# A change to a kernel

A Trainium2 kernel in raw Bass. Each change is traced through the code before it is run; then its result is given, and at the end why.

## The inputs

The reference program's inputs, by name, type and shape:

~~~text
x: float32 [32, 256, 256]
ctx_1024: float32 [32, 256, 256]
itok_BxS2_4_31999: int32 [32, 256]
ctxb_2048x64: float32 [32, 256, 64]
L0_xattn_A: float32 [64, 64]
L0_xattn_Bmat: float32 [256, 64]
L0_xattn_Cmat: float32 [64, 256]
L0_xattn_W_in: float32 [256, 256]
L0_xattn_b_in: float32 [256]
L0_xattn_W_qkv: float32 [768, 256]
L0_xattn_b_qkv: float32 [768]
L0_xattn_W_o: float32 [256, 256]
L0_xattn_b_o: float32 [256]
L0_xattn_W_prog: float32 [256, 64]
L0_xattn_b_prog: float32 [256]
L0_xattn_g1: float32 [256]
L0_xattn_beta1: float32 [256]
L0_xattn_g2: float32 [256]
L0_xattn_beta2: float32 [256]
~~~

## The kernel

This version passes the check below. Parts that the changes do not touch are left out, as marked.

~~~python
from contextlib import ExitStack
import concourse.bass as bass
from concourse import mybir
F32 = mybir.dt.float32
F32R = mybir.dt.float32r
ALU = mybir.AluOpType
ACT = mybir.ActivationFunctionType
AX = mybir.AxisListType
P = 128
EPS = 1e-5
def xattn_seq_kernel(nc, x, ctx_in, itok, probs, A, Bmat, Cmat, W_in, b_in, W_qkv, b_qkv, W_o, b_o,
                     W_prog, b_prog, g1, beta1, g2, beta2, out):
    B, T, H = x.shape
    S = A.shape[0]
    PR = probs.shape[2]
    HD = 32
    NH = H // HD
    NG = H // P
    NJ = P // HD
    NC = T // P
    SCALE = float(HD) ** -0.5
    TQ = P // B
    BS = 16
    TO = T // 4
    GB = 4
    NK = TO // BS
    assert 2 * S == P and NK * 2 * GB == B and NK % 2 == 0
    stack = ExitStack()
    with stack:
        def sb(name, shape, dt=F32):
            return stack.enter_context(nc.sbuf_tensor(name, shape, dt))
        def sem(name):
            return stack.enter_context(nc.semaphore(name))
        def sem2(name):
            return [sem(f"{name}{i}") for i in range(2)]
        ident = sb("ident", [P, P])
        sel_head = sb("sel_head", [P, NH], F32R)
        ones_hd = sb("ones_hd", [P, HD])
        minus_half = sb("minus_half", [P, 4])
        count_start = sb("count_start", [1, 5])
        wT = sb("wT", [P, NG, 3 * H])
        woT = sb("woT", [P, NG, H])
        wu_raw = sb("wu_raw", [P, NG, S])
        wu = sb("wu", [P, NG, S])
# ... lines 45 to 50 left out
        bqk = sb("bqk", [P, 4])
# ... lines 52 to 63 left out
        rstd1 = sb("rstd1", [P, 2, 4])
        xn = sb("xn", [P, 2, NC, H])
        cn = sb("cn", [P, 2, NC, H])
        xnT = sb("xnT", [P, NG, T])
        cnT = sb("cnT", [P, NG, T])
        qk32 = sb("qk32", [P, 2, NG, T])
        qk_hi = sb("qk_hi", [P, 2, NG, T], F32R)
        qk_lo = sb("qk_lo", [P, 2, NG, T], F32R)
        q_stack = [sb(f"q_stack{i}", [P, NJ, NG, T], F32R) for i in range(2)]
        k_stack = [sb(f"k_stack{i}", [P, NJ, NG, T], F32R) for i in range(2)]
        v_sb = sb("v_sb", [P, 2, NC, H])
        neg_max = sb("neg_max", [P, NC, NH])
        neg_maxT = sb("neg_maxT", [P, T], F32R)
        probs_exp = [sb(f"probs_exp{i}", [P, NC, NH, T]) for i in range(1)]
        rsum = sb("rsum", [P, NG, T])
        oT = rsum
        x1 = sb("x1", [P, NC, H])
        stat2 = sb("stat2", [P, 2, 6])
        mv2 = sb("mv2", [P, 2, 2])
        nmean2 = sb("nmean2", [P, 2])
        rstd2 = sb("rstd2", [P, 2])
        xn2 = sb("xn2", [P, NC, H])
        xn2T = sb("xn2T", [P, NG, T])
        mod_b = sb("mod_b", [P, 2, H])
        resid = sb("resid", [P, B, NC, H])
        spare = iter(range(3, B))
        def in_resid(rows, a, width):
            return resid[0:rows, next(spare)].rearrange("p c h -> p (c h)")[:, 0:a * width]\
                .rearrange("p (a w) -> p a w", a=a)
# ... lines 93 to 105 left out
        unit = [stack.enter_context(nc.psum_tensor(f"unit{i}", [P, NJ, T], F32)) for i in range(2)]
        bank = [stack.enter_context(nc.psum_tensor(f"bank{i}", [P, 2, T], F32)) for i in range(4)]
        bank_x, bank_c, bank_o, bank_sum = bank
        mod_dram = nc.dram_tensor("mod_scratch", [B, H], F32).ap()
# ... lines 110 to 112 left out
        consts_pool = sem("consts_pool")
        consts_dve = sem("consts_dve")
# ... lines 115 to 124 left out
        cT_done = sem("cT_done")
        q_psum = sem("q_psum")
        k_psum = sem("k_psum")
        v_psum = sem("v_psum")
        q_done = sem("q_done")
        k_done = sem("k_done")
        v_done = sem("v_done")
        q_split = sem("q_split")
        k_split = sem("k_split")
        stack_in = sem2("stack_in")
        score_psum = sem("score_psum")
        max_done = sem("max_done")
        maxT_psum = sem("maxT_psum")
        maxT_done = sem("maxT_done")
        logit_psum = sem("logit_psum")
        exp_done = sem("exp_done")
        pv_psum = sem("pv_psum")
        rsum_done = sem("rsum_done")
        oT_done = sem("oT_done")
        y_psum = sem("y_psum")
        x1_done = sem("x1_done")
        stats2_done = sem("stats2_done")
        norm2_done = sem("norm2_done")
        resid_done = sem("resid_done")
        x2T_psum = sem("x2T_psum")
        x2T_done = sem("x2T_done")
        u_psum = sem("u_psum")
        u_done = sem("u_done")
# ... lines 153 to 166 left out
        def wait(eng, s, value):
            if isinstance(value, int) and value <= 0:
                return
            eng.wait_ge(s, value)
        def wait_apart(eng, s, value):
            if isinstance(value, int) and value <= 0:
                return
            eng.wait_ge(s, value)
            if not isinstance(value, int):
                eng.nop(nofuse=True)
        def slots(eng, one_slot):
            for s in range(-4, 3):
                one_slot(s, s // 2, s % 2)
            with eng.Fori(1, B // 2 - 3) as i:
                one_slot(2 * i + 1, i, 1)
                one_slot(2 * i + 2, i + 1, 0)
            for s in range(B - 5, B + 1):
                one_slot(s, s // 2, s % 2)
        def has(s, lead):
            return not isinstance(s, int) or 0 <= s + lead < B
        block = stack.enter_context(nc.Block())
        @block.sync
        def _(sp):
# ... lines 190 to 207 left out
            def load_xc(b, parity):
                wait_apart(sp, norm1_done, b - 1)
                wait_apart(sp, resid_pre, b - 1)
                sp.dma_start(x_in[:, parity], x[b].rearrange("(c p) h -> p c h", p=P)
                             if isinstance(b, int) else
                             x[bass.ds(b, 1)].rearrange("a (c p) h -> p (a c) h", p=P)).then_inc(xc_in[parity], 16)
                sp.dma_start(c_in[:, parity], ctx_in[b].rearrange("(c p) h -> p c h", p=P)
                             if isinstance(b, int) else
                             ctx_in[bass.ds(b, 1)].rearrange("a (c p) h -> p (a c) h", p=P)).then_inc(xc_in[parity], 16)
            sp.dma_start(prob_in, probs.rearrange("b (k t) s -> (b k) (t s)", k=TQ)).then_inc(probs_in, 16)
            for dst, src in loads:
                sp.dma_start(dst, src, allow_slow_non_contiguous=True).then_inc(weights_in, 16)
            def one_slot(s, pair, parity):
                other = 1 - parity
                if has(s, 4):
                    load_xc(s + 4, parity)
                if isinstance(s, int) and s == 0:
                    sp.wait_ge(set_e, 12)
                    sp.dma_start(mod_dram, mod_rows[:]).then_inc(mod_out, 16)
                    sp.wait_ge(mod_out, 16)
                if has(s, -1):
                    wait_apart(sp, resid_done, s - 2)
                    sp.dma_start(mod_b[:, other, :],
                                 (mod_dram[s - 1:s] if isinstance(s, int) else mod_dram[bass.ds(s - 1, 1)])
                                 .broadcast_to([P, H])).then_inc(mod_in[other], 16)
                if has(s, 1):
                    wait_apart(sp, logit_psum, 4 * s)
                    for n, (ready, dst) in enumerate(((q_split, q_stack), (k_split, k_stack))):
                        wait_apart(sp, ready, s + 2)
                        for r in range(4):
                            lo = (r % 2) if n == 0 else (r // 2)
                            src = (qk_lo if lo else qk_hi)[:, n].bitcast(F32).rearrange("p g t -> p (g t)")
                            sp.dma_start(dst[other][HD * r:HD * r + HD].bitcast(F32)
                                         .rearrange("p j g t -> p j (g t)"), src).then_inc(stack_in[other], 16)
            slots(sp, one_slot)
            for c in range(T // TO):
                with sp.Fori(0, NK) as k:
                    for g in range(2):
                        wait_apart(sp, out_done[g], NK * c + k + 2)
                        sp.dma_start(out[bass.ds(2 * GB * k + GB * g, GB), TO * c:TO * c + TO].rearrange("b t h -> t b h"),
                                     out_tile[g][TO * (c % 2):TO * (c % 2) + TO]).then_inc(stored[g], 16)
            for g in range(2):
                sp.wait_ge(stored[g], 16 * (B // (2 * GB) * (T // TO) + 1))
        @block.gpsimd
        def _(pool):
            pool.memset(ident[:], 0.0).then_inc(consts_pool, 1)
            pool.memset(sel_batch[:], 1.0 / T).then_inc(consts_pool, 1)
            pool.wait_ge(consts_pool, 2)
            pool.affine_select(out=ident[:], in_=ident[:], compare_op=ALU.not_equal, fill=1.0, base=0,
                               pattern=[[-1, P]], channel_multiplier=1).then_inc(consts_pool, 1)
            pool.affine_select(out=sel_batch[:], in_=sel_batch[:], compare_op=ALU.is_ge, fill=0.0, base=0,
                               pattern=[[-TQ, B]], channel_multiplier=1).then_inc(consts_pool, 1)
            pool.wait_ge(consts_pool, 4)
            pool.affine_select(out=sel_batch[:], in_=sel_batch[:], compare_op=ALU.is_ge, fill=0.0, base=TQ - 1,
                               pattern=[[TQ, B]], channel_multiplier=-1).then_inc(consts_pool, 1)
            pool.wait_ge(consts_pool, 5)
            pool.wait_ge(consts_dve, 2)
            pool.wait_ge(set_e, 13)
            def one_slot(s, pair, parity):
                other = 1 - parity
                if has(s, 1):
                    if has(s, 0):
                        wait(pool, stack_in[parity], 128 * (pair + 1))
                    for n, (ready, split) in enumerate(((q_done, q_split), (k_done, k_split))):
                        wait(pool, ready, s + 2)
                        pool.tensor_tensor(qk_lo[:, n], qk32[:, n], qk_hi[:, n].bitcast(F32), ALU.subtract)\
                            .then_inc(split, 1)
                if has(s, 3):
                    wait(pool, stats1_done, s + 4)
                    pool.tensor_tensor(rstd1[:, other], rstd1[:, other], minus_half[:], ALU.pow)\
                        .then_inc(pool_pow1, 1)
                    wait(pool, pool_pow1, s + 4)
                    wait(pool, xT_psum, s + 2)
                    wait_apart(pool, cT_psum, s + 2)
                    for n, (src, dst) in enumerate(((x_in, xn), (c_in, cn))):
                        for c in range(NC):
                            m = 2 * n + c
                            last = pool.tensor_scalar(dst[:, other, c], src[:, other, c],
                                                      nmean1[:, other, m:m + 1], rstd1[:, other, m:m + 1],
                                                      ALU.add, ALU.mult)
                    last.then_inc(norm1_done, 1)
                    for c in range(NC):
                        dst = resid[:, s + 3, c] if isinstance(s, int) else resid[:, bass.ds(s + 3, 1), c]
                        a = x_in[:, other, c]
                        bb = bo[:]
                        if not isinstance(s, int):
                            a = a.unsqueeze(1)
                            bb = bb.unsqueeze(1)
                        last = pool.tensor_tensor(dst, a, bb, ALU.add)
                    last.then_inc(resid_pre, 1)
                if has(s, -1):
                    wait(pool, stats2_done, s)
                    pool.tensor_tensor(rstd2[:], rstd2[:], minus_half[:, 0:2], ALU.pow).then_inc(pool_pow2, 1)
                    wait(pool, pool_pow2, s)
                    wait_apart(pool, x2T_psum, s - 1)
                    for c in range(NC):
                        last = pool.tensor_scalar(xn2[:, c], x1[:, c], nmean2[:, c:c + 1], rstd2[:, c:c + 1],
                                                  ALU.add, ALU.mult)
                    last.then_inc(norm2_done, 1)
                if has(s, -1):
                    wait(pool, mod_in[other], 16 * (pair + parity))
                    for c in range(NC):
                        dst = resid[:, s - 1, c] if isinstance(s, int) else resid[:, bass.ds(s - 1, 1), c]
                        a, bb = x1[:, c], mod_b[:, other]
                        if not isinstance(s, int):
                            a, bb = a.unsqueeze(1), bb.unsqueeze(1)
                        last = pool.tensor_tensor(dst, a, bb, ALU.add)
                    last.then_inc(resid_done, 1)
            slots(pool, one_slot)
            def load_u(k, h):
                wait_apart(pool, z_ready, BS * (k - 1) + 1)
                pool.tensor_copy(ring[S:P, BS * h:BS * h + BS, :], yu[S:P, bass.ds(BS * k, BS), :]).then_inc(u_loaded, 1)
            pool.wait_ge(resid_done, B)
            pool.wait_ge(cT_psum, B)
            pool.wait_ge(u_done, B)
            load_u(0, 0)
            load_u(1, 1)
            with pool.Fori(1, T // (2 * BS)) as i:
                for h in range(2):
                    load_u(2 * i + h, h)
        @block.scalar
        def _(act):
            act.wait_ge(set_e, 13)
            def copy_v(s, pair, parity):
                if has(s, 1):
                    wait(act, v_psum, s + 2)
                    wait(act, pv_psum, s)
                    act.activation(v_sb[:, 1 - parity], bank_c[:], ACT.Identity).then_inc(v_done, 1)
            def one_slot(s, pair, parity):
                other = 1 - parity
                if has(s, 1):
                    wait(act, xT_psum, s + 2)
                    wait(act, q_psum, s + 1)
                    act.activation(xnT[:], bank_x[:], ACT.Identity).then_inc(xT_done, 1)
                    wait(act, cT_psum, s + 2)
                    wait(act, v_psum, s + 1)
                    act.activation(cnT[:], bank_c[:], ACT.Identity).then_inc(cT_done, 1)
                    for n, (ready, split, done, bnk) in enumerate(((q_psum, q_split, q_done, bank_x),
                                                                   (k_psum, k_split, k_done, bank_c))):
                        wait(act, ready, s + 2)
                        wait(act, split, s + 1)
                        if has(s, 0):
                            wait(act, stack_in[parity], 128 * (pair + 1))
                        for dst in (qk32, qk_hi):
                            for g in range(NG):
                                last = act.activation(dst[:, n, g], bnk[:, g], ACT.Identity,
                                                      bias=bqk[:, 2 * n + g:2 * n + g + 1])
                        last.then_inc(done, 1)
                if has(s, 0):
                    for n in range(4):
                        g, c = divmod(n, 2)
                        wait(act, logit_psum, 4 * s + n + 1)
                        if n == 0:
                            wait(act, pv_psum, s)
                        act.activation(probs_exp[0][:, c, NJ * g:NJ * g + NJ], unit[n % 2][:], ACT.Exp,
                                       scale=SCALE).then_inc(exp_done, 1)
                        if n == 0:
                            copy_v(s, pair, parity)
                else:
                    copy_v(s, pair, parity)
                if has(s, -1):
                    wait(act, x2T_psum, s)
                    wait(act, u_psum, s - 1)
                    act.activation(xn2T[:], bank_x[:], ACT.Identity).then_inc(x2T_done, 1)
                    wait(act, u_psum, s)
                    dst = yu[S:P, :, s - 1:s] if isinstance(s, int) else yu[S:P, :, bass.ds(s - 1, 1)]
                    act.activation(dst, bank_c[S:P, 0, :].unsqueeze(2), ACT.Identity,
                                   bias=bu[S:P, :]).then_inc(u_done, 1)
            slots(act, one_slot)
            act.wait_ge(x2T_done, B)
            act.wait_ge(u_psum, B)
            act.activation(xn2T[0:1, 0, 0:1], xn2T[0:1, 0, 0:1], ACT.Silu)
            with act.Fori(0, T // (2 * BS)) as i:
                for h in range(2):
                    act.wait_ge(ring_free, 2 * i + h + 1)
                    for j in range(BS):
                        act.wait_ge(z_ready, 2 * BS * i + BS * h + j + 1)
                        act.activation(ring[0:S, BS * h + j, :], bank[j % 2][0:S, 0, 0:B], ACT.Silu)\
                            .then_inc(y_ready, 1)
        @block.vector
        def _(dve):
            dve.memset(ones_hd[:], 1.0).then_inc(consts_dve, 1)
            dve.memset(minus_half[:], -0.5)
            dve.memset(rsum[:], 0.0).then_inc(consts_dve, 1)
            for g in range(2):
                dve.memset(count_start[:, 2 * g:2 * g + 1], 0.0).then_inc(out_done[g], 1)
                dve.memset(count_start[:, 2 * g + 1:2 * g + 2], 0.0).then_inc(stored[g], 16)
            dve.memset(count_start[:, 4:5], 0.0).then_inc(ring_free, 2)
            dve.wait_ge(consts_dve, 2)
            dve.tensor_copy(neg_maxT[:], rsum[:, 0]).then_inc(consts_dve, 1)
            dve.wait_ge(consts_pool, 3)
            dve.tensor_copy(sel_head[:], ident[:, 0:NH]).then_inc(consts_dve, 1)
            dve.wait_ge(probs_in, 16)
            dve.tensor_reduce(prob_part[:], prob_in.rearrange("p (t s) -> p s t", s=PR), AX.X, ALU.add)\
                .then_inc(consts_dve, 1)
            dve.wait_ge(weights_in, 16 * 21)
            for r in range(6):
                dve.wait_ge(set_t, r // 2 + 1)
                src = (unit[0], unit[1], bank_x)[r // 2]
                flat = (src[:].rearrange("p a b -> p (a b)"))[:, 256 * (r % 2):256 * (r % 2) + 256]
                flat = flat.rearrange("p (k c) -> p k c", k=NG)
                dst = wT[:, :, P * r:P * r + P]
                if r < 4:
                    for k in range(NG):
# ... lines 412 to 426 left out
            dve.wait_ge(set_t, 6)
            dve.tensor_tensor(bqk[:], bank_x[:, 0, 0:4], bqk_perm[:], ALU.add).then_inc(set_e, 1)
            dve.tensor_tensor(bv[:], bank_x[:, 0, 4:6], bv_nat[:], ALU.add).then_inc(set_e, 1)
            dve.tensor_copy(bu[S:P, :], bank_x[S:P, 0, 8:9]).then_inc(set_e, 1)
            dve.wait_ge(set_t, 7)
            dve.tensor_tensor(mod_rows[:], bank_o[0:B, 0, :], bprog_row[:, 0], ALU.add).then_inc(set_e, 1)
            dve.wait_ge(set_t, 8)
            dve.tensor_tensor(bo[:], bank_c[:, 0], bo_row[:, 0], ALU.add).then_inc(set_e, 1)
            for k in range(NG):
                dve.tensor_scalar(wT[:, k], wT[:, k], vecs[:, 0, k:k + 1], None, ALU.mult)
                ins = dve.tensor_scalar(wu[:, k], wu_raw[:, k], vecs[:, 2, k:k + 1], None, ALU.mult)
            ins.then_inc(set_e, 1)
            def one_slot(s, pair, parity):
                other = 1 - parity
                if has(s, 0):
                    for n in range(4):
                        g, c = divmod(n, 2)
                        wait(dve, score_psum, 4 * s + n + 1)
                        if n == 0:
                            wait(dve, maxT_psum, s)
                        dve.tensor_reduce(neg_max[:, c, NJ * g:NJ * g + NJ], unit[n % 2][:], AX.X, ALU.max,
                                          negate=True).then_inc(max_done, 1)
                    wait(dve, maxT_psum, s + 1)
                    wait(dve, logit_psum, 4 * s)
                    dve.tensor_copy(neg_maxT[0:NH, :], unit[1][0:NH, 0, :]).then_inc(maxT_done, 1)
                if has(s, -1):
                    wait(dve, pv_psum, s)
                    wait(dve, y_psum, s - 1)
                    dve.reciprocal(rsum[:], bank_sum[:]).then_inc(rsum_done, 1)
                    wait(dve, rsum_done, s)
                    dve.tensor_tensor(oT[:], bank_o[:], rsum[:], ALU.mult).then_inc(oT_done, 1)
                if has(s, 4):
                    wait(dve, xc_in[parity], 32 * (pair + 3))
                    wait(dve, stats1_done, s + 4)
                    wait(dve, norm1_done, s + 3)
                    for n, src in enumerate((x_in, c_in)):
                        for c in range(NC):
                            last = dve.bn_stats(stat1[:, 2 * n + c], src[:, parity, c])
                    last.then_inc(dve_stat1, 1)
                    wait_apart(dve, dve_stat1, s + 5)
                    for m in range(4):
                        last = dve.bn_aggr(mv1[:, parity, m], stat1[:, m])
                    last.then_inc(dve_mv1, 1)
                    wait(dve, dve_mv1, s + 5)
                    dve.tensor_scalar(nmean1[:, parity], mv1[:, parity, :, 0], -1.0, None, ALU.mult)
                    dve.tensor_scalar(rstd1[:, parity], mv1[:, parity, :, 1], EPS, None, ALU.add)\
                        .then_inc(stats1_done, 1)
                if has(s, -1):
                    wait(dve, y_psum, s)
                    wait(dve, resid_done, s - 1)
                    wait(dve, norm2_done, s - 1)
                    wait(dve, resid_pre, s)
                    if isinstance(s, int):
                        dve.tensor_tensor(x1[:], bank_x[:], resid[:, s - 1], ALU.add).then_inc(x1_done, 1)
                    else:
                        dve.tensor_tensor(x1[:].unsqueeze(1), bank_x[:].unsqueeze(1), resid[:, bass.ds(s - 1, 1)], ALU.add)\
                            .then_inc(x1_done, 1)
                    wait(dve, x1_done, s)
                    for c in range(NC):
                        last = dve.bn_stats(stat2[:, c], x1[:, c])
                    last.then_inc(dve_stat2, 1)
                    wait_apart(dve, dve_stat2, s)
                    for c in range(NC):
                        last = dve.bn_aggr(mv2[:, c], stat2[:, c])
                    last.then_inc(dve_mv2, 1)
                    wait(dve, norm2_done, s - 1)
                    wait_apart(dve, dve_mv2, s)
                    dve.tensor_scalar(nmean2[:], mv2[:, :, 0], -1.0, None, ALU.mult)
                    dve.tensor_scalar(rstd2[:], mv2[:, :, 1], EPS, None, ALU.add).then_inc(stats2_done, 1)
            slots(dve, one_slot)
            def write_back(k, h):
                wait(dve, y_ready, BS * k + BS + 1)
                dve.tensor_copy(yu[0:S, bass.ds(BS * k, BS), :], ring[0:S, BS * h:BS * h + BS, :]).then_inc(ring_free, 1)
            def outputs(c, k):
                q = NK * c + k
                dve.wait_ge(ring_free, NK * (c + 1) + 2)
                dve.tensor_copy(yu_stage, yu[:, TO * c:TO * c + TO, bass.ds(2 * GB * k, 2 * GB)]
                                .rearrange("p t b -> p b t")).then_inc(stage_done, 1)
                rows = slice(TO * (c % 2), TO * (c % 2) + TO)
                for g in range(2):
                    wait_apart(dve, stored[g], 16 * q + 16)
                    wait_apart(dve, out_psum, 2 * q + g + 1)
                    dve.tensor_tensor(out_tile[g][rows], unit[g][rows],
                                      resid[rows, bass.ds(2 * GB * k + GB * g, GB), c // 2], ALU.add)\
                        .then_inc(out_done[g], 1)
# ... lines 512 to 527 left out
        def _(pe):
            pe.wait_ge(consts_pool, 3)
            pe.wait_ge(weights_in, 16 * 21)
            for r in range(6):
# ... lines 532 to 544 left out
            for k in range(NG):
                for m in range(NG):
                    pe.matmul(bank_sum[:, 0, S * k:S * k + S], win_nat[:, m, P * k:P * k + P], bmat[:, m],
                              start=(m == 0), stop=(m == NG - 1))
            pe.wait_ge(consts_dve, 5)
            pe.wait_ge(consts_pool, 5)
            pe.matmul(bank_sum[0:PR, 1, 0:B], prob_part[:], sel_batch[:], start=True, stop=True).then_inc(set_t, 1)
            pe.wait_ge(set_e, 8)
            for r in range(6):
# ... lines 554 to 560 left out
            last.then_inc(set_t, 1)
            pe.matmul(bank_o[0:B, 0, :], prob_meanT[:], wprogT[:], start=True, stop=True).then_inc(set_t, 1)
            pe.wait_ge(set_e, 10)
            for k in range(NG):
# ... lines 565 to 567 left out
            pe.wait_ge(set_e, 14)
            pe.wait_ge(consts_dve, 4)
            def transposes(src, other, dst):
                for c in range(NC):
                    for k in range(NG):
                        last = pe.transpose(dst[:, k, P * c:P * c + P], src[:, other, c, P * k:P * k + P], ident[:])
                return last
            def project(n, bnk, src):
                for g in range(NG):
                    for k in range(NG):
                        last = pe.matmul(bnk[:, g], wT[:, k, H * n + P * g:H * n + P * g + P], src[:, k],
                                         start=(k == 0), stop=(k == NG - 1))
                return last
            def one_slot(s, pair, parity):
                other = 1 - parity
                def scores(b, parity, n):
                    g, c = divmod(n, 2)
                    if n < 2:
                        wait(pe, exp_done, 4 * b - 1 + n)
                    else:
                        wait(pe, max_done, 4 * b + n - 1)
                    for j in range(NJ):
                        last = pe.matmul(unit[n % 2][:, j], q_stack[parity][:, j, g, P * c:P * c + P],
                                         k_stack[parity][:, j, g], start=True, stop=True)
                    last.then_inc(score_psum, 1)
                def logits(n):
                    g, c = divmod(n, 2)
                    if n == 1:
                        wait(pe, maxT_done, s + 1)
                    elif n > 1:
                        wait(pe, exp_done, 4 * s + n - 1)
                    for j in range(NJ):
                        pe.matmul(unit[n % 2][:, j], k_stack[parity][:, j, g, P * c:P * c + P],
                                  q_stack[parity][:, j, g], start=True, stop=False)
                        if n == 0 and j == 0:
                            wait(pe, maxT_done, s + 1)
                        last = pe.matmul(unit[n % 2][:, j], sel_head[:, NJ * g + j:NJ * g + j + 1].broadcast_to([P, P]),
                                         neg_maxT[:],
                                         start=False, stop=True)
                    last.then_inc(logit_psum, 1)
                def values(n):
                    g, c = divmod(n, 2)
                    wait(pe, exp_done, 4 * s + n + 1)
                    if n == 0:
                        wait(pe, v_done, s + 1)
                        wait(pe, oT_done, s)
                    for bnk in (bank_o, bank_sum):
                        for j in range(NJ):
                            h = NJ * g + j
                            w = v_sb[:, parity, c, HD * h:HD * h + HD] if bnk is bank_o else ones_hd[:]
                            last = pe.matmul(bnk[HD * j:HD * j + HD, g], w, probs_exp[0][:, c, h],
                                             start=(c == 0), stop=(c == NC - 1), tile_position=(0, HD * j))
                    if n == 3:
                        last.then_inc(pv_psum, 1)
                if has(s, 1):
                    wait(pe, norm1_done, s + 2)
                    wait(pe, q_done, s + 1)
                    wait(pe, x2T_done, s - 1)
                    transposes(xn, other, bank_x).then_inc(xT_psum, 1)
                    wait(pe, v_done, s + 1)
                    wait(pe, u_done, s - 1)
                    transposes(cn, other, bank_c).then_inc(cT_psum, 1)
                    wait(pe, xT_done, s + 2)
                    project(0, bank_x, xnT).then_inc(q_psum, 1)
                if has(s, 0):
                    scores(s, parity, 2)
                if has(s, 1):
                    wait(pe, cT_done, s + 2)
                    project(1, bank_c, cnT).then_inc(k_psum, 1)
                if has(s, 0):
                    scores(s, parity, 3)
                    wait(pe, max_done, 4 * s + 4)
                    for c in range(NC):
                        last = pe.transpose(unit[1][0:NH, 0, P * c:P * c + P], neg_max[:, c], ident[:])
                    last.then_inc(maxT_psum, 1)
                    logits(0)
                if has(s, 1):
                    wait(pe, k_done, s + 2)
                    for c in range(NC):
                        for k in range(NG):
                            last = pe.matmul(bank_c[:, c], cnT[:, k, P * c:P * c + P], wT[:, k, 2 * H:3 * H],
                                             start=(k == 0), stop=(k == NG - 1))
                    last.then_inc(v_psum, 1)
                if has(s, 0):
                    logits(1)
                if has(s, -1):
                    wait(pe, oT_done, s)
                    if has(s, 1):
                        wait(pe, q_done, s + 2)
                    else:
                        wait(pe, x2T_done, s - 1)
                    for c in range(NC):
                        for g in range(NG):
                            last = pe.matmul(bank_x[:, c], oT[:, g, P * c:P * c + P], woT[:, g],
                                             start=(g == 0), stop=(g == NG - 1))
                    last.then_inc(y_psum, 1)
                if has(s, 0):
                    values(0)
                    logits(2)
                    values(1)
                    logits(3)
                    values(2)
                    values(3)
                if has(s, -1):
                    wait(pe, norm2_done, s)
                    wait(pe, x1_done, s)
                    for c in range(NC):
                        for k in range(NG):
                            last = pe.transpose(bank_x[:, k, P * c:P * c + P], xn2[:, c, P * k:P * k + P], ident[:])
                    last.then_inc(x2T_psum, 1)
                if has(s, 1):
                    wait(pe, stack_in[other], 128 * (pair + parity + 1))
                    scores(s + 1, other, 0)
                    scores(s + 1, other, 1)
                if has(s, -1):
                    wait(pe, x2T_done, s)
                    if has(s, 1):
                        wait(pe, v_done, s + 2)
                    else:
                        wait(pe, u_done, s - 1)
                    for k in range(NG):
                        last = pe.matmul(bank_c[S:P, 0, :], wu[:, k], xn2T[:, k], start=(k == 0), stop=(k == NG - 1))
                    last.then_inc(u_psum, 1)
            slots(pe, one_slot)
            def output(c, k, n):
                q, g = NK * c + k, n // GB
                if n == 0:
                    pe.wait_ge(stage_done, q + 1)
                if n % GB == 0:
                    pe.wait_ge(out_done[g], q + 1)
                prod = pe.matmul(unit[g][TO * (c % 2):TO * (c % 2) + TO, n % GB], yu_stage[:, n], c2[:],
                                 start=True, stop=True)
                if n % GB == GB - 1:
                    prod.then_inc(out_psum, 1)
            for c in range(T // TO):
                with pe.Fori(0, NK // 2) as i:
                    for h in range(2):
                        k = 2 * i + h
                        pe.wait_ge(u_loaded, NK * c + k + 1)
                        for j in range(BS):
                            pe.wait_ge(y_ready, TO * c + BS * k + j + 1)
                            pe.matmul(bank[j % 2][0:S, 0, 0:B], aT2[:], ring[:, (BS * h + j - 1) % (2 * BS), :],
                                      start=True, stop=True).then_inc(z_ready, 1)
                            if c > 0 and j >= BS - 2 * GB:
                                output(c - 1, k, j - (BS - 2 * GB))
# ... lines 713 to 715 left out
_INS = ["x", "ctx_1024", "itok_BxS2_4_31999", "ctxb_2048x64", "L0_xattn_A", "L0_xattn_Bmat", "L0_xattn_Cmat",
        "L0_xattn_W_in", "L0_xattn_b_in", "L0_xattn_W_qkv", "L0_xattn_b_qkv", "L0_xattn_W_o", "L0_xattn_b_o",
        "L0_xattn_W_prog", "L0_xattn_b_prog", "L0_xattn_g1", "L0_xattn_beta1", "L0_xattn_g2", "L0_xattn_beta2"]
def kernel(**inputs):
# ... lines 720 to 725 left out
    for name in _INS:
        a = np.ascontiguousarray(inputs[name])
        arrays[f"in_{name}"] = a
        args.append(nc.dram_tensor(f"in_{name}", a.shape, mb.dt.from_np(a.dtype), kind="ExternalInput").ap())
    out = nc.dram_tensor("out_0", inputs["x"].shape, mb.dt.float32, kind="ExternalOutput").ap()
# ... lines 731 to 734 left out
~~~

## The check

Each version is built for the chip and then run in the instruction-level simulator with its race detector on. The run must end, and the outputs must be finite and agree with the reference within bounds. A version can fail by a data race, a semaphore race, a deadlock, NaN or inf, wrong values, a read of memory that it has not written, or a refusal by the build. The simulator fills memory that was never written with NaN and refuses most reads of bytes that still belong to an earlier tile.

## Change 1, to the kernel above

~~~diff
--- before.py
+++ after.py
@@ -18,6 +18,8 @@
     NG = H // P
     NJ = P // HD
     NC = T // P
+    STACK = 7 * 16
+    MR = 3 * HD
     SCALE = float(HD) ** -0.5
     TQ = P // B
     BS = 16
@@ -34,7 +36,7 @@
         def sem2(name):
             return [sem(f"{name}{i}") for i in range(2)]
         ident = sb("ident", [P, P])
-        sel_head = sb("sel_head", [P, NH], F32R)
+        zeros = sb("zeros", [NH, P])
         ones_hd = sb("ones_hd", [P, HD])
         minus_half = sb("minus_half", [P, 4])
         count_start = sb("count_start", [1, 5])
@@ -72,8 +74,7 @@
         q_stack = [sb(f"q_stack{i}", [P, NJ, NG, T], F32R) for i in range(2)]
         k_stack = [sb(f"k_stack{i}", [P, NJ, NG, T], F32R) for i in range(2)]
         v_sb = sb("v_sb", [P, 2, NC, H])
-        neg_max = sb("neg_max", [P, NC, NH])
-        neg_maxT = sb("neg_maxT", [P, T], F32R)
+        neg_max = sb("neg_max", [P, NC, MR + NH])
         probs_exp = [sb(f"probs_exp{i}", [P, NC, NH, T]) for i in range(1)]
         rsum = sb("rsum", [P, NG, T])
         oT = rsum
@@ -134,8 +135,10 @@
         stack_in = sem2("stack_in")
         score_psum = sem("score_psum")
         max_done = sem("max_done")
-        maxT_psum = sem("maxT_psum")
-        maxT_done = sem("maxT_done")
+        maxT0_psum = sem("maxT0_psum")
+        maxT1_psum = sem("maxT1_psum")
+        maxT0_done = sem("maxT0_done")
+        maxT1_done = sem("maxT1_done")
         logit_psum = sem("logit_psum")
         exp_done = sem("exp_done")
         pv_psum = sem("pv_psum")
@@ -232,10 +235,13 @@
                                  .broadcast_to([P, H])).then_inc(mod_in[other], 16)
                 if has(s, 1):
                     wait_apart(sp, logit_psum, 4 * s)
+                    sp.dma_start(q_stack[other][MR:MR + NH].bitcast(F32).rearrange("p j g (n w) -> p (j g n) w", w=P),
+                                 zeros[:].unsqueeze(1).broadcast_to([NH, NJ * NG * T // P, P]))\
+                        .then_inc(stack_in[other], 16)
                     for n, (ready, dst) in enumerate(((q_split, q_stack), (k_split, k_stack))):
                         wait_apart(sp, ready, s + 2)
-                        for r in range(4):
-                            lo = (r % 2) if n == 0 else (r // 2)
+                        for r in range(3):
+                            lo = r == (1 if n == 0 else 2)
                             src = (qk_lo if lo else qk_hi)[:, n].bitcast(F32).rearrange("p g t -> p (g t)")
                             sp.dma_start(dst[other][HD * r:HD * r + HD].bitcast(F32)
                                          .rearrange("p j g t -> p j (g t)"), src).then_inc(stack_in[other], 16)
@@ -261,13 +267,20 @@
             pool.affine_select(out=sel_batch[:], in_=sel_batch[:], compare_op=ALU.is_ge, fill=0.0, base=TQ - 1,
                                pattern=[[TQ, B]], channel_multiplier=-1).then_inc(consts_pool, 1)
             pool.wait_ge(consts_pool, 5)
+            pool.memset(neg_max[:], 0.0).then_inc(consts_pool, 1)
+            pool.memset(zeros[:], 0.0).then_inc(consts_pool, 1)
+            pool.wait_ge(consts_pool, 7)
+            for n in range(2):
+                pool.tensor_copy(k_stack[n][MR:P], ident[MR:P, MR:MR + NH].rearrange("p (g j) -> p j g", j=NJ)
+                                 .unsqueeze(3).broadcast_to([P - MR, NJ, NG, T])).then_inc(consts_pool, 1)
+            pool.wait_ge(consts_pool, 9)
             pool.wait_ge(consts_dve, 2)
             pool.wait_ge(set_e, 13)
             def one_slot(s, pair, parity):
                 other = 1 - parity
                 if has(s, 1):
                     if has(s, 0):
-                        wait(pool, stack_in[parity], 128 * (pair + 1))
+                        wait(pool, stack_in[parity], STACK * (pair + 1))
                     for n, (ready, split) in enumerate(((q_done, q_split), (k_done, k_split))):
                         wait(pool, ready, s + 2)
                         pool.tensor_tensor(qk_lo[:, n], qk32[:, n], qk_hi[:, n].bitcast(F32), ALU.subtract)\
@@ -328,11 +341,16 @@
         @block.scalar
         def _(act):
             act.wait_ge(set_e, 13)
-            def copy_v(s, pair, parity):
-                if has(s, 1):
-                    wait(act, v_psum, s + 2)
-                    wait(act, pv_psum, s)
-                    act.activation(v_sb[:, 1 - parity], bank_c[:], ACT.Identity).then_inc(v_done, 1)
+            def split_in(s, pair, parity, n, ready, split, done):
+                wait(act, ready, s + 2)
+                wait(act, split, s + 1)
+                if has(s, 0):
+                    wait(act, stack_in[parity], STACK * (pair + 1))
+                for dst in (qk32, qk_hi):
+                    for g in range(NG):
+                        last = act.activation(dst[:, n, g], bank_x[:, g], ACT.Identity,
+                                              bias=bqk[:, 2 * n + g:2 * n + g + 1])
+                last.then_inc(done, 1)
             def one_slot(s, pair, parity):
                 other = 1 - parity
                 if has(s, 1):
@@ -340,19 +358,21 @@
                     wait(act, q_psum, s + 1)
                     act.activation(xnT[:], bank_x[:], ACT.Identity).then_inc(xT_done, 1)
                     wait(act, cT_psum, s + 2)
+                    wait(act, k_psum, s + 1)
                     wait(act, v_psum, s + 1)
                     act.activation(cnT[:], bank_c[:], ACT.Identity).then_inc(cT_done, 1)
-                    for n, (ready, split, done, bnk) in enumerate(((q_psum, q_split, q_done, bank_x),
-                                                                   (k_psum, k_split, k_done, bank_c))):
-                        wait(act, ready, s + 2)
-                        wait(act, split, s + 1)
-                        if has(s, 0):
-                            wait(act, stack_in[parity], 128 * (pair + 1))
-                        for dst in (qk32, qk_hi):
-                            for g in range(NG):
-                                last = act.activation(dst[:, n, g], bnk[:, g], ACT.Identity,
-                                                      bias=bqk[:, 2 * n + g:2 * n + g + 1])
-                        last.then_inc(done, 1)
+                    split_in(s, pair, parity, 0, q_psum, q_split, q_done)
+                if has(s, 0):
+                    wait(act, maxT0_psum, s + 1)
+                    act.activation(q_stack[parity][MR:MR + NH, :, :, 0:P].rearrange("p j g t -> p (j g) t"),
+                                   unit[0][MR:MR + NH, 0:1, 0:P].broadcast_to([NH, NH, P]), ACT.Identity)\
+                        .then_inc(maxT0_done, 1)
+                if has(s, 1):
+                    wait(act, v_psum, s + 2)
+                    wait(act, pv_psum, s)
+                    act.activation(v_sb[:, 1 - parity], bank_c[:], ACT.Identity).then_inc(v_done, 1)
+                if has(s, 1):
+                    split_in(s, pair, parity, 1, k_psum, k_split, k_done)
                 if has(s, 0):
                     for n in range(4):
                         g, c = divmod(n, 2)
@@ -361,10 +381,6 @@
                             wait(act, pv_psum, s)
                         act.activation(probs_exp[0][:, c, NJ * g:NJ * g + NJ], unit[n % 2][:], ACT.Exp,
                                        scale=SCALE).then_inc(exp_done, 1)
-                        if n == 0:
-                            copy_v(s, pair, parity)
-                else:
-                    copy_v(s, pair, parity)
                 if has(s, -1):
                     wait(act, x2T_psum, s)
                     wait(act, u_psum, s - 1)
@@ -394,9 +410,10 @@
                 dve.memset(count_start[:, 2 * g + 1:2 * g + 2], 0.0).then_inc(stored[g], 16)
             dve.memset(count_start[:, 4:5], 0.0).then_inc(ring_free, 2)
             dve.wait_ge(consts_dve, 2)
-            dve.tensor_copy(neg_maxT[:], rsum[:, 0]).then_inc(consts_dve, 1)
-            dve.wait_ge(consts_pool, 3)
-            dve.tensor_copy(sel_head[:], ident[:, 0:NH]).then_inc(consts_dve, 1)
+            for n in range(2):
+                dve.tensor_copy(q_stack[n][MR:P].rearrange("p j g t -> p j (g t)"),
+                                rsum[MR:P].rearrange("p g t -> p (g t)").unsqueeze(1)
+                                .broadcast_to([P - MR, NJ, NG * T])).then_inc(consts_dve, 1)
             dve.wait_ge(probs_in, 16)
             dve.tensor_reduce(prob_part[:], prob_in.rearrange("p (t s) -> p s t", s=PR), AX.X, ALU.add)\
                 .then_inc(consts_dve, 1)
@@ -443,12 +460,12 @@
                         g, c = divmod(n, 2)
                         wait(dve, score_psum, 4 * s + n + 1)
                         if n == 0:
-                            wait(dve, maxT_psum, s)
-                        dve.tensor_reduce(neg_max[:, c, NJ * g:NJ * g + NJ], unit[n % 2][:], AX.X, ALU.max,
+                            wait(dve, maxT1_psum, s)
+                        dve.tensor_reduce(neg_max[:, c, MR + NJ * g:MR + NJ * g + NJ], unit[n % 2][:], AX.X, ALU.max,
                                           negate=True).then_inc(max_done, 1)
-                    wait(dve, maxT_psum, s + 1)
-                    wait(dve, logit_psum, 4 * s)
-                    dve.tensor_copy(neg_maxT[0:NH, :], unit[1][0:NH, 0, :]).then_inc(maxT_done, 1)
+                    wait(dve, maxT1_psum, s + 1)
+                    dve.tensor_copy(q_stack[parity][MR:MR + NH, :, :, P:T].rearrange("p j g t -> p (j g) t"),
+                                    unit[1][MR:MR + NH, 0:1, P:T].broadcast_to([NH, NH, P])).then_inc(maxT1_done, 1)
                 if has(s, -1):
                     wait(dve, pv_psum, s)
                     wait(dve, y_psum, s - 1)
@@ -477,9 +494,9 @@
                     wait(dve, norm2_done, s - 1)
                     wait(dve, resid_pre, s)
                     if isinstance(s, int):
-                        dve.tensor_tensor(x1[:], bank_x[:], resid[:, s - 1], ALU.add).then_inc(x1_done, 1)
+                        dve.tensor_tensor(x1[:], bank_c[:], resid[:, s - 1], ALU.add).then_inc(x1_done, 1)
                     else:
-                        dve.tensor_tensor(x1[:].unsqueeze(1), bank_x[:].unsqueeze(1), resid[:, bass.ds(s - 1, 1)], ALU.add)\
+                        dve.tensor_tensor(x1[:].unsqueeze(1), bank_c[:].unsqueeze(1), resid[:, bass.ds(s - 1, 1)], ALU.add)\
                             .then_inc(x1_done, 1)
                     wait(dve, x1_done, s)
                     for c in range(NC):
@@ -590,20 +607,19 @@
                         last = pe.matmul(unit[n % 2][:, j], q_stack[parity][:, j, g, P * c:P * c + P],
                                          k_stack[parity][:, j, g], start=True, stop=True)
                     last.then_inc(score_psum, 1)
+                def maxima(c, done):
+                    wait(pe, max_done, 4 * s + 3 + c)
+                    pe.transpose(unit[c][0:MR + NH, 0, P * c:P * c + P], neg_max[:, c], ident[:]).then_inc(done, 1)
                 def logits(n):
                     g, c = divmod(n, 2)
-                    if n == 1:
-                        wait(pe, maxT_done, s + 1)
+                    if n == 0:
+                        wait(pe, maxT0_done, s + 1)
+                        wait(pe, maxT1_done, s + 1)
                     elif n > 1:
                         wait(pe, exp_done, 4 * s + n - 1)
                     for j in range(NJ):
-                        pe.matmul(unit[n % 2][:, j], k_stack[parity][:, j, g, P * c:P * c + P],
-                                  q_stack[parity][:, j, g], start=True, stop=False)
-                        if n == 0 and j == 0:
-                            wait(pe, maxT_done, s + 1)
-                        last = pe.matmul(unit[n % 2][:, j], sel_head[:, NJ * g + j:NJ * g + j + 1].broadcast_to([P, P]),
-                                         neg_maxT[:],
-                                         start=False, stop=True)
+                        last = pe.matmul(unit[n % 2][:, j], k_stack[parity][:, j, g, P * c:P * c + P],
+                                         q_stack[parity][:, j, g], start=True, stop=True)
                     last.then_inc(logit_psum, 1)
                 def values(n):
                     g, c = divmod(n, 2)
@@ -621,44 +637,44 @@
                         last.then_inc(pv_psum, 1)
                 if has(s, 1):
                     wait(pe, norm1_done, s + 2)
-                    wait(pe, q_done, s + 1)
+                    wait(pe, k_done, s + 1)
                     wait(pe, x2T_done, s - 1)
                     transposes(xn, other, bank_x).then_inc(xT_psum, 1)
                     wait(pe, v_done, s + 1)
                     wait(pe, u_done, s - 1)
                     transposes(cn, other, bank_c).then_inc(cT_psum, 1)
+                if has(s, 0):
+                    scores(s, parity, 2)
+                if has(s, 1):
                     wait(pe, xT_done, s + 2)
                     project(0, bank_x, xnT).then_inc(q_psum, 1)
                 if has(s, 0):
-                    scores(s, parity, 2)
+                    scores(s, parity, 3)
+                    maxima(0, maxT0_psum)
                 if has(s, 1):
                     wait(pe, cT_done, s + 2)
-                    project(1, bank_c, cnT).then_inc(k_psum, 1)
-                if has(s, 0):
-                    scores(s, parity, 3)
-                    wait(pe, max_done, 4 * s + 4)
-                    for c in range(NC):
-                        last = pe.transpose(unit[1][0:NH, 0, P * c:P * c + P], neg_max[:, c], ident[:])
-                    last.then_inc(maxT_psum, 1)
-                    logits(0)
-                if has(s, 1):
-                    wait(pe, k_done, s + 2)
                     for c in range(NC):
                         for k in range(NG):
                             last = pe.matmul(bank_c[:, c], cnT[:, k, P * c:P * c + P], wT[:, k, 2 * H:3 * H],
                                              start=(k == 0), stop=(k == NG - 1))
                     last.then_inc(v_psum, 1)
                 if has(s, 0):
+                    maxima(1, maxT1_psum)
+                if has(s, 1):
+                    wait(pe, q_done, s + 2)
+                    project(1, bank_x, cnT).then_inc(k_psum, 1)
+                if has(s, 0):
+                    logits(0)
                     logits(1)
                 if has(s, -1):
                     wait(pe, oT_done, s)
                     if has(s, 1):
-                        wait(pe, q_done, s + 2)
+                        wait(pe, v_done, s + 2)
                     else:
-                        wait(pe, x2T_done, s - 1)
+                        wait(pe, u_done, s - 1)
                     for c in range(NC):
                         for g in range(NG):
-                            last = pe.matmul(bank_x[:, c], oT[:, g, P * c:P * c + P], woT[:, g],
+                            last = pe.matmul(bank_c[:, c], oT[:, g, P * c:P * c + P], woT[:, g],
                                              start=(g == 0), stop=(g == NG - 1))
                     last.then_inc(y_psum, 1)
                 if has(s, 0):
@@ -670,21 +686,21 @@
                     values(3)
                 if has(s, -1):
                     wait(pe, norm2_done, s)
-                    wait(pe, x1_done, s)
+                    if has(s, 1):
+                        wait(pe, k_done, s + 2)
+                    else:
+                        wait(pe, x2T_done, s - 1)
                     for c in range(NC):
                         for k in range(NG):
                             last = pe.transpose(bank_x[:, k, P * c:P * c + P], xn2[:, c, P * k:P * k + P], ident[:])
                     last.then_inc(x2T_psum, 1)
                 if has(s, 1):
-                    wait(pe, stack_in[other], 128 * (pair + parity + 1))
+                    wait(pe, stack_in[other], STACK * (pair + parity + 1))
                     scores(s + 1, other, 0)
                     scores(s + 1, other, 1)
                 if has(s, -1):
                     wait(pe, x2T_done, s)
-                    if has(s, 1):
-                        wait(pe, v_done, s + 2)
-                    else:
-                        wait(pe, u_done, s - 1)
+                    wait(pe, x1_done, s)
                     for k in range(NG):
                         last = pe.matmul(bank_c[S:P, 0, :], wu[:, k], xn2T[:, k], start=(k == 0), stop=(k == NG - 1))
                     last.then_inc(u_psum, 1)
~~~

### Trace

1. Hunks in order.
 - Constants: `STACK = 112`, `MR = 96`.
 - Buffers: `sel_head` and `neg_maxT` go, `zeros` [8,128] comes, and `neg_max` widens to [128,2,104].
 - Semaphores: `maxT0/1_psum` and `maxT0/1_done` replace one pair.
 - SP: a zeros DMA into `q_stack[other][96:104]`, then three row blocks per stack instead of four.
 - Pool: memsets of `neg_max` and `zeros`, selector rows 96:128 of both `k_stack`s, `consts_pool` up to 9.
 - ACT: `split_in` always reads `bank_x`; a maxT0 copy comes in; the `v_sb` copy moves up.
 - DVE: prelude zeroes `q_stack` rows 96:128; maxT1 goes into `q_stack`; x1 reads `bank_c`.
 - PE: `maxima`, single-matmul `logits`, k projected into `bank_x`, y into `bank_c`, waits changed.

2. Sizes. `2 * S == P` gives S=64. T=256 and H=256 fit the printed slices, so NH=8, NG=2, NJ=4, NC=2, TO=64, NK=4, B=32. SBUF growth is 512 + 768 - 32 - 1024 = 224 bytes per partition. The full total cannot be formed with lines 45 to 50 and others left out, and the growth is small.

3. Is the algebra kept? q rows are hi, lo, hi (`r == 1`) and k rows are hi, hi, lo (`r == 2`). The product is hi·hi + lo·hi + hi·lo, dropping only lo·lo. `k_stack` row 96+h at [j,g] is `ident[96+h, 96+4g+j]`, which is 1 exactly for h=4g+j. Rows 104 to 127 are zero on both sides. With -max in q row 96+h, each logit gets its own head's term. With zeros there, a score gets nothing. The small rounding of the max cancels, because numerator and `bank_sum` use the same exponentials.

4. Shapes. The zeros DMA destination is [8, 4·2·2=16, 128], and its source broadcasts to [8,16,128]. The maxT0 output `p (j g) t` merges with step T into [8,8,128], and the input broadcasts [8,1,128] to the same. The transpose of `neg_max[:, c]` [128,104] gives [104,128] in `unit[c]`, 512 bytes in one bank, starting at partition 0. Its reads start at partition 96. ScalarE and VectorE may read PSUM per the Trainium skill's PSUM page, and Pool touches only SBUF here. F32R stacks were already filled by DMA through `.bitcast(F32)`, and the new engine writers output F32R.

5. Who writes first? `neg_max` columns 0:96 come from `pool.memset(neg_max[:], 0.0)`. Could DVE's first write at column 96 collide with it? DVE waits `score_psum` 1, PE's score waits `stack_in`, and SP's stack DMAs wait `q_split` 1. Pool issues that split after `pool.wait_ge(consts_pool, 9)`. The chain also covers the `k_stack` selector rows and `ident`.

6. Does the first zeros DMA, in slot -1, read `zeros` too early? `logit_psum` is not waited on there (4·-1). SP has already run `load_xc(2)` with `norm1_done` ≥ 1 in slot -2 and `load_xc(3)` with 2 in slot -1. Pool raises it after its wait for 9. The DMA also follows DVE's prelude zeroing of those rows: that raises `consts_dve` to 3 and 4, PE waits `pe.wait_ge(consts_dve, 5)` before later `set_t`, DVE follows with `set_e`, and Pool waits `set_e` 13. Closed. Prelude totals stay 5, so PE's waits for 4 and 5 still hold.

7. `stack_in` count: 1+3+3 DMAs give 7·16=112. Slot -1: PE waits `STACK * (-1 + 1 + 1)` = 112 on index 0. Slot 0 (pair 0, parity 0): 112 on index 1. Slot 1 (pair 0, parity 1): 224 on index 0. Last fill in slot 30 (pair 15, parity 0): 16·112 on index 1.

8. The zeros DMA now precedes `wait_apart(sp, ready, s + 2)`. Can its increment meet an older wait? In slot s it raises the semaphore last filled for batch s-1. Pool's wait on it is in slot s-1, before `q_split` s+1, which SP awaited in slot s-1. ACT's waits precede its exponentials of slot s-1, and `logit_psum` 4s needs exponentials of that slot. PE waited in slot s-2. All old waits are passed, so the full-count rule of the Trainium skill's DMA page is respected.

9. Overwrites of `q_stack` rows 96:104. The zeros land after logits of batch s-1. ACT writes columns 0:128 after `maxT0_psum`, which PE raises after `scores` 2 and 3. DVE writes columns 128:256 after `maxT1_psum`. Matmuls complete in program order per the Trainium skill's TensorE page, so both scores are read by then. `logits(0)` waits both done semaphores. The deleted DVE wait on `logit_psum` guarded `neg_maxT`, which no longer exists; the stack slot's reuse is guarded by SP's wait.

10. Unit banks. `maxima(0)` waits `max_done` 4s+3 (n=2 read of `unit[0]`, both heads groups of c=0 ready); `maxima(1)` waits 4s+4. `logits(1)` has no own wait, but `logits(0)` already awaited `maxT1_done`, the last reader of `unit[1]`. `neg_max` for the next batch waits `maxT1_psum` s, after both transposes in PE order.

11. `bank_x` through slot s: xn transpose, `xT_done`, q, `q_done` s+2, k, `k_done` s+2, x2T, `x2T_done`. The next slot waits `k_done` and `x2T_done`. `bank_c`: cn transpose, `cT_done`, v, `v_done` s+2, y, `x1_done` s, u, `u_done`. Every engine change has its wait. `cnT` is now read by v then k, and ACT waits both `k_psum` and `v_psum` s+1 before rewriting it.

12. Is there a cycle? PE's k needs `q_done`, whose ACT work precedes maxT0. ACT's maxT0 needs `maxima(0)`, placed before v; v's copy needs v and `pv_psum` s from the previous slot; split k needs k, before `logits(0)`. DVE's maxT1 needs `maxima(1)`, before k. y needs `oT_done` s, which DVE does after maxT1. Pool's norm2 needs `k_done` s+2 earlier in its slot, and PE issued k before x2T.

13. Edges. Slot -1 has no maxima; v, k and both score groups flow. Slot 31 skips projections: y waits `u_done` 30, x2T waits `x2T_done` 30, and both were raised in slot 30. Slot 32 waits 31 likewise. The final phase enters after `u_loaded`, behind Pool's `u_done` 32.

14. Weighing: no fault stands. The riskiest new access is the early zeros DMA into `q_stack[other]`, closed by `wait_apart(sp, logit_psum, 4 * s)` together with SP's earlier `q_split` wait. Left-out lines and the untotalled SBUF remain as residual risk. The forecast is that the version passes.

Verdict before the run: it passes the check (chance of passing: 87 in 100).

### Result

The version passed the check.

## Why change 1 passed

A near version failed with a data race:

~~~text
PsumBankConflict: PSUM bank conflict (core 0): Activation READ(unit1) and the earlier DVE READ(unit1) both use PSUM bank 2, partitions 96-127, and nothing orders them: the earlier instruction is DVE instruction #81 and engine Activation is only synchronized with DVE instructions through #80.
Prior Instruction I-1519 : DVE TensorCopy wait:S[maxT_psum]>=1 out=[dt.float32r@q_stack0_set+196608:[[2048, 8], [512, 4], [1, 256]]] in=[dt.float32@unit1_set+98304:[[1024, 8], [0, 4], [1, 256]]]  update:S[maxT0_done]++1
[cut]
~~~

From that version to this one (the hunks that bear on the fault; one other is left out):

~~~diff
--- before.py
+++ after.py
@@ -362,11 +363,13 @@
                     act.activation(cnT[:], bank_c[:], ACT.Identity).then_inc(cT_done, 1)
                     split_in(s, pair, parity, 0, q_psum, q_split, q_done)
+                if has(s, 0):
+                    wait(act, maxT0_psum, s + 1)
+                    act.activation(q_stack[parity][MR:MR + NH, :, :, 0:P].rearrange("p j g t -> p (j g) t"),
+                                   unit[0][MR:MR + NH, 0:1, 0:P].broadcast_to([NH, NH, P]), ACT.Identity)\
+                        .then_inc(maxT0_done, 1)
+                if has(s, 1):
                     wait(act, v_psum, s + 2)
                     wait(act, pv_psum, s)
                     act.activation(v_sb[:, 1 - parity], bank_c[:], ACT.Identity).then_inc(v_done, 1)
-                if has(s, 0):
-                    wait(act, maxT_psum, s + 1)
-                    act.activation(q_stack[parity][MR:MR + NH, :, 1], unit[1][MR:MR + NH, 0:1, :]
-                                   .broadcast_to([NH, NJ, T]), ACT.Identity).then_inc(maxT1_done, 1)
                 if has(s, 1):
                     split_in(s, pair, parity, 1, k_psum, k_split, k_done)
@@ -458,10 +461,10 @@
                         wait(dve, score_psum, 4 * s + n + 1)
                         if n == 0:
-                            wait(dve, maxT_psum, s)
+                            wait(dve, maxT1_psum, s)
                         dve.tensor_reduce(neg_max[:, c, MR + NJ * g:MR + NJ * g + NJ], unit[n % 2][:], AX.X, ALU.max,
                                           negate=True).then_inc(max_done, 1)
-                    wait(dve, maxT_psum, s + 1)
-                    dve.tensor_copy(q_stack[parity][MR:MR + NH, :, 0], unit[1][MR:MR + NH, 0:1, :]
-                                    .broadcast_to([NH, NJ, T])).then_inc(maxT0_done, 1)
+                    wait(dve, maxT1_psum, s + 1)
+                    dve.tensor_copy(q_stack[parity][MR:MR + NH, :, :, P:T].rearrange("p j g t -> p (j g) t"),
+                                    unit[1][MR:MR + NH, 0:1, P:T].broadcast_to([NH, NH, P])).then_inc(maxT1_done, 1)
                 if has(s, -1):
                     wait(dve, pv_psum, s)
@@ -605,11 +608,13 @@
                                          k_stack[parity][:, j, g], start=True, stop=True)
                     last.then_inc(score_psum, 1)
+                def maxima(c, done):
+                    wait(pe, max_done, 4 * s + 3 + c)
+                    pe.transpose(unit[c][0:MR + NH, 0, P * c:P * c + P], neg_max[:, c], ident[:]).then_inc(done, 1)
                 def logits(n):
                     g, c = divmod(n, 2)
                     if n == 0:
                         wait(pe, maxT0_done, s + 1)
-                    elif n == 1:
                         wait(pe, maxT1_done, s + 1)
-                    else:
+                    elif n > 1:
                         wait(pe, exp_done, 4 * s + n - 1)
                     for j in range(NJ):
@@ -646,4 +651,5 @@
                 if has(s, 0):
                     scores(s, parity, 3)
+                    maxima(0, maxT0_psum)
                 if has(s, 1):
                     wait(pe, cT_done, s + 2)
@@ -654,8 +660,5 @@
                     last.then_inc(v_psum, 1)
                 if has(s, 0):
-                    wait(pe, max_done, 4 * s + 4)
-                    for c in range(NC):
-                        last = pe.transpose(unit[1][0:MR + NH, 0, P * c:P * c + P], neg_max[:, c], ident[:])
-                    last.then_inc(maxT_psum, 1)
+                    maxima(1, maxT1_psum)
                 if has(s, 1):
                     wait(pe, q_done, s + 2)
~~~

The weak place is the pair of maximum copies, which run on two engines with nothing between them.

In the near version one `maxT_psum` released both: ACT's `activation` and DVE's `tensor_copy` each read `unit[1][MR:MR + NH, 0:1, :]`. The message names that pair: both engines read unit1 in bank 2, partitions 96-127. The Trainium skill's PSUM page gives the rule: two engines on one bank and quadrant at once collide, reads against reads included. Page and message agree.

Here `maxima(c, done)` writes `unit[c][0:MR + NH, 0, P * c:P * c + P]`. ACT reads `unit[0]` for c=0, and DVE reads `unit[1]` for c=1. A unit holds 4·256·4 = 4096 bytes per partition, two banks, so the copies never share a bank.

DVE's remaining reads of `unit[0]` are ordered too. `wait(pe, max_done, 4 * s + 3 + c)` with c=0 comes after the n=2 reduce. The n=3 reduce, which may overlap ACT's copy, reads `unit[1]`. The next n=0 reduce follows scores that wait on later exponentials.

Splitting by token half makes each logits group need both halves, hence both done waits at `if n == 0`.

On a chip. No chip run of this version is shown, and a pass in the simulator leaves that open.

The trace in hindsight. The forecast was right. Step 10 came nearest: it placed `maxima(0)` after the n=2 reduce, at `max_done` 4s+3, and the reuse of `unit[1]` after its copy (step 9 has `logits(0)` wait for both copies). It never asked whether ACT's and DVE's copies could meet in one bank, which is the fault that the near version shows; the separation stands in the code but was not argued. Step 2's doubt about the untotalled SBUF is settled by the build, and step 14's residual risk from left-out lines did not show in this run. Step 14's choice of riskiest access, the zeros DMA, is sound but is not where the near version broke.

To carry over. When a PSUM result is copied out by two engines released without order between them, check the bank and 32-partition quadrant of each read, since two reads collide as well.
